# A change to a kernel

A Trainium2 kernel in raw Bass. Each change is traced through the code before it is run; then its result is given, and at the end why.

## The inputs

From the reference program:

~~~python
kernel_name = 'mk_seq_postln_d1_jaxref_r8_f9eae1'
_drawn_inputs = setup_inputs
def setup_inputs(seed: int=0):
    np.random.seed(seed)
    _w = jnp.asarray
    def _L0_attn_setup():
        import jax, jax.numpy as jnp
        import numpy as np
        import math
        B, S, HID = (2, 500, 128)
        H, W, STRIDE = (16, 64, 32)
        D = HID // H
        key = jax.random.key(seed)
        ks = jax.random.split(key, 10)
        std = 0.02
        inp = {'hidden_states': jax.random.normal(ks[0], (B, S, HID), dtype=jnp.float32), 'Wq': jax.random.normal(ks[1], (HID, HID), dtype=jnp.float32) * std, 'bq': jnp.zeros((HID,), dtype=jnp.float32), 'Wk': jax.random.normal(ks[2], (HID, HID), dtype=jnp.float32) * std, 'bk': jnp.zeros((HID,), dtype=jnp.float32), 'Wv': jax.random.normal(ks[3], (HID, HID), dtype=jnp.float32) * std, 'bv': jnp.zeros((HID,), dtype=jnp.float32), 'Wo': jax.random.normal(ks[4], (HID, HID), dtype=jnp.float32) * std, 'bo': jnp.zeros((HID,), dtype=jnp.float32), 'pos_bias': jax.random.normal(ks[5], (H, W, W), dtype=jnp.float32) * std}
        return inp
    _L0_attn_in = _L0_attn_setup()
    def _L0_ffn_setup():
        import jax, jax.numpy as jnp
        import numpy as np
        TOP_K = 2
        key = jax.random.key(seed)
        k0, k1, k2, k3, k4 = jax.random.split(key, 5)
        B, S, D, H, E = (4, 256, 128, 256, 8)
        x = jax.random.normal(k0, (B, S, D), dtype=jnp.float32)
        router_w = jax.random.normal(k1, (E, D), dtype=jnp.float32) * D ** (-0.5)
        w_gate = jax.random.normal(k2, (E, D, H), dtype=jnp.float32) * D ** (-0.5)
        w_up = jax.random.normal(k3, (E, D, H), dtype=jnp.float32) * D ** (-0.5)
        w_down = jax.random.normal(k4, (E, H, D), dtype=jnp.float32) * H ** (-0.5)
        return {'x': x, 'router_w': router_w, 'w_gate': w_gate, 'w_up': w_up, 'w_down': w_down}
    _L0_ffn_in = _L0_ffn_setup()
    _d = {'L0_attn_hidden_states': _L0_attn_in['hidden_states'], 'L0_attn_Wq': _L0_attn_in['Wq'], 'L0_attn_bq': _L0_attn_in['bq'], 'L0_attn_Wk': _L0_attn_in['Wk'], 'L0_attn_bk': _L0_attn_in['bk'], 'L0_attn_Wv': _L0_attn_in['Wv'], 'L0_attn_bv': _L0_attn_in['bv'], 'L0_attn_Wo': _L0_attn_in['Wo'], 'L0_attn_bo': _L0_attn_in['bo'], 'L0_attn_pos_bias': _L0_attn_in['pos_bias'], 'L0_ffn_router_w': _L0_ffn_in['router_w'], 'L0_ffn_w_gate': _L0_ffn_in['w_gate'], 'L0_ffn_w_up': _L0_ffn_in['w_up'], 'L0_ffn_w_down': _L0_ffn_in['w_down']}
    _x0 = _d['L0_attn_hidden_states']
    _d['L0_attn_hidden_states'] = jax.random.normal(jax.random.fold_in(jax.random.key(seed), 1), (32, 256, 128), dtype=_x0.dtype)
    del _x0
    return _d
def setup_inputs(seed=0):
    import zlib
    import numpy as np
    out = dict(_drawn_inputs(seed))
    spreads = {'L0_attn_bq': (0.0, 0.8),
     'L0_attn_bk': (0.0, 2.0),
     'L0_attn_bv': (0.0, 0.1),
     'L0_attn_bo': (0.0, 0.1)}
    factors = {'L0_attn_Wq': 7.716, 'L0_attn_Wk': 7.525, 'L0_attn_pos_bias': 26.638}
    for name, (base, spread) in spreads.items():
        noise = np.random.default_rng([zlib.crc32(name.encode()), seed]).standard_normal(out[name].shape)
        drawn = base * np.exp(spread * noise) if base else spread * noise
        out[name] = jnp.asarray(drawn.astype(out[name].dtype))
    for name, factor in factors.items():
        out[name] = (out[name] * factor).astype(out[name].dtype)
    return out
~~~

## The kernel

This version passes the check below. Parts that the changes do not touch are left out, as marked.

~~~python
from contextlib import ExitStack
import concourse.bass as bass
from concourse import mybir
F32 = mybir.dt.float32
F32R = mybir.dt.float32r
F16 = mybir.dt.float16
BF16 = mybir.dt.bfloat16
U32 = mybir.dt.uint32
I32 = mybir.dt.int32
ALU = mybir.AluOpType
ACT = mybir.ActivationFunctionType
AX_X = mybir.AxisListType.X
P = 128
B, S, DM = 32, 256, 128
H, W, STRIDE = 16, 64, 32
D = DM // H
E, HID = 8, 256
# ... lines 18 to 20 left out
STEPS = B // 2
TOK = 2 * S
TT = TOK // P
CHUNKS = B * S // TOK
N_TOK = B * S
TOP = 2
ROW = DM + 2
# ... lines 28 to 32 left out
G = 4
C = 4
# ... lines 35 to 41 stand in the diff
def place(j, g):
    return 4 * g + j
def build(nc, x, wq, bq, wk, bk, wv, bv, wo, bo, bias, bias_t, rw_t, wg, wu, wd, out):
# ... lines 45 to 47 left out
    results = nc.dram_tensor("results", (TOP * N_TOK + (E + SPARE) * TOK, DM), F32, kind="Internal").ap()
    results_steps = results[0:TOP * N_TOK, :].rearrange("(i t p c) d -> i p t c d", t=TT, p=P, c=TOP)
    x_steps = x.rearrange("b s d -> (b s) d").rearrange("(i t p) d -> i p t d", t=TT, p=P)
    x1_steps = x1_dram.rearrange("(i t p) d -> i p t d", t=TT, p=P)
    out_steps = out.rearrange("b s d -> (b s) d").rearrange("(i t p) d -> i p t d", t=TT, p=P)
    with ExitStack() as ctx:
        def sb(name, shape, dt=F32):
            return ctx.enter_context(nc.sbuf_tensor(name, shape, dt))
        def sem(name):
            return ctx.enter_context(nc.semaphore(name))
        bank = [ctx.enter_context(nc.psum_tensor(f"bank{i}", [P, 512], F32)) for i in range(2)]
        score_ps = ctx.enter_context(nc.psum_tensor("score_ps", [P, 2, 512], F32))
        scoret_ps = ctx.enter_context(nc.psum_tensor("scoret_ps", [P, 2, 512], F32))
        o_ps = ctx.enter_context(nc.psum_tensor("o_ps", [P, 512], F32))
        ctx_ps = ctx.enter_context(nc.psum_tensor("ctx_ps", [P, 512], F32))
        ident = sb("ident", [P, P])
# ... lines 64 to 68 left out
        w_q, w_k, w_v, w_o = (sb(n, [P, P]) for n in ("w_q", "w_k", "w_v", "w_o"))
# ... lines 70 to 78 left out
        rows_sb = sb("rows_sb", [P, TOP, TT, ROW])
# ... lines 80 to 82 left out
        def sb(name, shape, dt=F32):
            return attention.enter_context(nc.sbuf_tensor(name, shape, dt))
        x_sb = sb("x_sb", [P, 2, TT, P])
        xb_sb = sb("xb_sb", [P, 2, TT, P])
        xt_sb = sb("xt_sb", [P, 2, TOK])
        qk_f = sb("qk_f", [P, 2, TOK])
        qk_hl = sb("qk_hl", [P, 2, 2, TOK], F16)
        stack = sb("stack", [P, 2, 2, G, TOK], F16)
# ... lines 91 to 97 stand in the diff
        o_sb = sb("o_sb", [P, 2, 2, 8, D])
        ctxt_sb = sb("ctxt_sb", [P, TOK])
# ... lines 100 to 105 left out
        tri = sb("tri", [P, P], BF16)
        ones = sb("ones", [P, P], BF16)
# ... lines 108 to 121 left out
        logit_ps, chain, neg_done, expo_done = sem("logit_ps"), sem("chain"), sem("neg_done"), sem("expo_done")
# ... lines 123 to 130 left out
        x_in = sem("x_in")
        xt_ps = sem("xt_ps")
        xt_ready = sem("xt_ready")
# ... lines 134 to 147 stand in the diff
        res_done, stats_done, mv_done = sem("res_done"), sem("stats_done"), sem("mv_done")
        ve_done, rstd_done, x1_done, x1_out = sem("ve_done"), sem("rstd_done"), sem("x1_done"), sem("x1_out")
# ... lines 150 to 162 left out
        LINKS = 15
        def after(eng, semaphore, count):
            if not isinstance(count, int) or count > 0:
                eng.wait_ge(semaphore, count)
        def settle(eng):
# ... lines 168 to 173 stand in the diff
            with eng.Fori(1, STEPS // 2 - 2) as t:
                step(2 * t, 0, False, False)
# ... lines 176 to 181 stand in the diff
            nc.gpsimd.wait_ge(rows_made, k + 1)
            settle(nc.gpsimd)
            for c in range(TOP):
                for q in range(TT):
                    n = TT * c + q
                    nc.gpsimd.indirect_dma_start(slots, bass.IndirectOffsetOnAxis(ap=slot_at[:, n:n + 1], axis=0),
                                                 rows_sb[:, c, q, :], None).then_inc(scattered, 16)
        with nc.Block() as block:
            @block.sync
            def _(sp):
# ... lines 192 to 194 left out
                    sp.dma_start(dst[:, :], src.rearrange("(p a) -> p a", a=1)).then_inc(consts_in, 16)
                sp.dma_start(b_o[:, :], bo.rearrange("(a d) -> a d", a=1).to_broadcast([P, DM])).then_inc(consts_in, 16)
# ... lines 197 to 205 stand in the diff
                    for rows in (0, 64):
                        sp.dma_start(prob[rows:rows + 64, n, :], src).then_inc(bias_in, 16)
# ... lines 208 to 238 left out
                    stacks(k, par, 1, t_stacked)
                def weights():
# ... lines 241 to 253 stand in the diff
                    sp.dma_start(x1_steps[k], x1_sb[:, par, :, :]).then_inc(x1_out, 16)
# ... lines 255 to 270 stand in the diff
                load(2, 0)
# ... lines 272 to 278 stand in the diff
                    at = E * REGION + n * TOK
                    sp.dma_start(slots[at:at + TOK, :].rearrange("(t p) c -> p t c", p=P), fill[:, n, :, :]).then_inc(filled, 16)
                all_steps(sp, step)
                store(STEPS - 1, 1)
                sp.wait_ge(x1_out, 16 * STEPS)
            @block.gpsimd
            def _(pool):
                count = [0]
                def link(ins):
                    count[0] += 1
                    ins.then_inc(made, 1)
                    pool.wait_ge(made, count[0])
                link(pool.memset(ident[:, :], 0.0))
                link(pool.affine_select(out=ident[:, :], in_=ident[:, :], compare_op=ALU.not_equal, fill=1.0, base=0,
                                        pattern=[[-1, P]], channel_multiplier=1))
                link(pool.memset(fold_f[:, :], 0.0))
                for base in (0, 64, -64):
                    link(pool.affine_select(out=fold_f[:, :], in_=fold_f[:, :], compare_op=ALU.not_equal, fill=1.0,
                                            base=base, pattern=[[-1, P]], channel_multiplier=1))
                link(pool.tensor_copy(fold[:, :], fold_f[:, :]))
                link(pool.memset(half[:, :], 1.0))
                link(pool.affine_select(out=half[:, :], in_=half[:, :], compare_op=ALU.is_ge, fill=0.0, base=0,
                                        pattern=[[1, P]], channel_multiplier=-64))
                link(pool.affine_select(out=half[:, :], in_=half[:, :], compare_op=ALU.is_ge, fill=0.0, base=63,
# ... lines 303 to 312 stand in the diff
                    for n in range(2):
                        pool.wait_ge(qk_copied, 2 * k + n + 1)
                        settle(pool)
                        pool.tensor_copy(qk_hl[:, n, 0, :], qk_f[:, n, :]).then_inc(halves, 1)
                        pool.wait_ge(halves, 4 * k + 2 * n + 1)
                        pool.tensor_tensor(qk_hl[:, n, 1, :], qk_f[:, n, :], qk_hl[:, n, 0, :], ALU.subtract).then_inc(halves, 1)
                def norm(k, par):
                    pool.wait_ge(mv_done, k + 1)
                    settle(pool)
                    pool.tensor_scalar(ve[:, :], mean_var[:, :, 1], EPS, None, ALU.add).then_inc(ve_done, 1)
# ... lines 323 to 329 stand in the diff
                                                  ALU.subtract, ALU.mult)
                    last.then_inc(x1_done, 1)
                def powers(k):
                    pool.wait_ge(neg_done, k + 1)
# ... lines 334 to 348 stand in the diff
                link(pool.memset(diag[:, :, :, :], 0.0))
                for n, shares in enumerate(SHARES):
# ... lines 351 to 358 left out
                link(pool.affine_select(out=tri[:, :], in_=ones[:, :], compare_op=ALU.is_gt, fill=0.0, base=0,
                                        pattern=[[1, P]], channel_multiplier=-1))
                link(pool.memset(member[:, :, :], 0.0))
                for c in range(TOP):
                    for q in range(TT):
                        link(pool.iota(rows_sb[:, c, q, DM + 1:DM + 2], pattern=[[0, 1]], base=TOP * P * q + c,
                                       channel_multiplier=TOP, allow_small_or_imprecise_dtypes=True))
                link(pool.memset(v_sb[:, :, :, :, :, :], 0.0))
                for a in range(2):
                    for par in range(2):
                        link(pool.memset(v_sb[64 * a:64 * a + 64, par, :, :, a, D:D + 1], 1.0))
# ... lines 370 to 374 left out
                pool.wait_ge(fill_made, 1)
# ... lines 376 to 382 stand in the diff
            @block.scalar
            def _(act):
# ... lines 385 to 387 left out
                def xt_copy(k, par):
                    act.wait_ge(xt_ps, k + 1)
                    after(act, v_ps, 2 * (k - 1))
                    act.copy(xt_sb[:, par, :], bank[1][:, :]).then_inc(xt_ready, 1)
                def qk_copy(k):
                    for n, (b, s) in enumerate(((b_qs, SCALE), (b_k, 1.0))):
                        act.wait_ge(qk_ps, 2 * k + n + 1)
                        after(act, halves, 4 * k - 2 + 2 * n)
                        act.activation(qk_f[:, n, :], bank[n][:, :], ACT.Identity, bias=b[:, :], scale=s).then_inc(qk_copied, 1)
                def v_copy(k, par, n):
                    u0, u1 = ((0, 4), (4, NU))[n]
                    act.wait_ge(v_ps, 2 * k + n + 1)
                    after(act, pv_done, NU * (k - 1))
# ... lines 401 to 411 stand in the diff
                        last = act.copy(rows_sb[:, c, :, 0:DM], x1_sb[:, par, :, :])
                    last.then_inc(rows_made, 1)
                def ctx_copy(k):
                    act.wait_ge(ctx_done, NU * (k + 1))
# ... lines 416 to 423 stand in the diff
                        act.activation(prob[:, (par + u) % 2, :], scoret_ps[:, :, :].rearrange("p b c -> p (b c)"),
# ... lines 425 to 438 stand in the diff
                act.wait_ge(constants, 1)
# ... lines 440 to 447 stand in the diff
                dve.wait_ge(bias_in, 64)
# ... lines 449 to 452 left out
                dve.memset(max_rows[:, :, :], 0.0).then_inc(rows_cleared, 1)
                dve.memset(blocks[:, 1, :, :, :, :], 0.0).then_inc(cleared, 1)
                def maximum(k, par, v, ps=score_ps):
# ... lines 456 to 465 stand in the diff
                    o = o_ps[:, 0:144].rearrange("p (h a d) -> p h a d", h=8, a=2)
                    dve.reciprocal(recip[:, :, :], o[:, :, :, D]).then_inc(recip_done, 1)
                    dve.wait_ge(recip_done, n + 1)
                    after(dve, ctx_done, n - 1)
                    dve.tensor_tensor(o_sb[:, (par + u) % 2, :, :, :].rearrange("p a h d -> p h a d"), o[:, :, :, 0:D],
                                      recip[:, :, :].unsqueeze(3).to_broadcast([P, 8, 2, D]), ALU.mult).then_inc(norm_done, 1)
                def residual(k, par):
                    dve.wait_ge(wo_ps, k + 1)
                    dve.wait_ge(xb_ready, k + 1)
                    after(dve, x1_done, k)
                    dve.tensor_tensor(res[:, :, :], bank[0][:, :].rearrange("p (t d) -> p t d", t=TT), xb_sb[:, par, :, :],
                                      ALU.add).then_inc(res_done, 1)
                    dve.wait_ge(res_done, k + 1)
# ... lines 479 to 486 left out
                def link(ins, k, n):
# ... lines 488 to 497 stand in the diff
                    dve.tensor_scalar(neg_top[:, :].rearrange("p (t c) -> p t c", t=TT), top[:, :, 0:TOP], -1.0, None,
# ... lines 499 to 508 left out
                def gates(k):
# ... lines 510 to 516 left out
                    after(dve, scattered, 16 * TOP * TT * k)
                    settle(dve)
                    last = dve.tensor_tensor(rows_sb[:, :, :, DM], gate2[:, :, :].rearrange("p t c -> p c t"),
                                             ginv[:, :].unsqueeze(1).to_broadcast([P, TOP, TT]), ALU.mult)
                    if not (isinstance(k, int) and k == 0):
                        last = dve.tensor_scalar(rows_sb[:, :, :, DM + 1], rows_sb[:, :, :, DM + 1], float(TOP * TOK), None,
                                                 ALU.add)
                    link(last, k, 11)
# ... lines 525 to 531 stand in the diff
                    for c in range(TOP):
                        last = dve.tensor_tensor(picked[:, c, :, :], pick[:, c, :, :], slot_of[:, :, :], ALU.mult)
                    link(last, k, 13)
                    link(dve.tensor_reduce(slot_f[:, :], picked[:, :, :, :].rearrange("p c t e -> p (c t) e"), AX_X, ALU.add),
# ... lines 536 to 562 stand in the diff
                dve.tensor_copy(fill_at[:, :], counts[:, (STEPS - 1) % 2, :]).then_inc(tables_begun, 1)
                dve.wait_ge(tables_begun, 1)
            @block.tensor
            def _(pe):
                pe.wait_ge(consts_in, 16 * N_CONST)
                pe.wait_ge(first_constants, 1)
# ... lines 569 to 591 stand in the diff
                def logits(k):
                    pe.wait_ge(x1t_ready, k + 1)
                    for t in range(TT):
                        last = pe.matmul(bank[1][:, t * E:(t + 1) * E], x1t_sb[:, t * P:(t + 1) * P], rw_sb[:, :],
                                         start=True, stop=True)
# ... lines 597 to 631 stand in the diff
                    for g in range(G):
                        for a in range(2):
                            t0 = UNITS[u][a]
# ... lines 635 to 639 left out
                def bias_s(k, v, ps=score_ps, behind=0):
                    after(pe, max_done, NU * k + v - behind)
                    for n in range(2):
                        for a in range(2):
                            rows = slice(64 * a, 64 * a + 64)
                            pe.matmul(ps[rows, n, :], fold[:, rows], bias_hl[:, 0, n * 512:n * 512 + 512],
                                      start=True, stop=False, skip_group_check=True)
                def bias_t(i, u):
                    after(pe, exp_done, NU * i + u)
                    for n in range(2):
                        for a in range(2):
                            rows = slice(64 * a, 64 * a + 64)
                            pe.matmul(scoret_ps[rows, n, :], fold[:, rows], bias_hl[:, 1, n * 512:n * 512 + 512],
                                      start=True, stop=False, skip_group_check=True)
                def scores(k, par, v, ps=score_ps):
                    if v == 0:
                        pe.wait_ge(s_stacked, 80 * (k + 1))
                    products(ps, par, v, 0, 1).then_inc(s_ready, 1)
# ... lines 658 to 664 stand in the diff
                            pe.matmul(scoret_ps[rows, n, :], half[:, rows],
                                      max_rows[:, u * H + 8 * n:u * H + 8 * n + 8, :].rearrange("a h q -> a (h q)"),
                                      start=False, stop=False, skip_group_check=True)
                    products(scoret_ps, par, u, 1, 0).then_inc(st_ready, 1)
                def values(i, par, u):
                    n = NU * i + u
                    pe.wait_ge(exp_done, n + 1)
# ... lines 672 to 677 stand in the diff
                        last = pe.matmul(o_ps[rows, cols], prob[:, (par + u) % 2, h * W:(h + 1) * W],
                                         v_sb[:, par, u, h, :, :].rearrange("p a d -> p (a d)"), start=True, stop=True)
                    last.then_inc(pv_done, 1)
                def context(i, par, u):
                    pe.wait_ge(norm_done, NU * i + u + 1)
# ... lines 683 to 685 left out
                    for a in range(2):
                        t0 = UNITS[u][a]
                        for e in range(2):
                            rows = slice(64 * e, 64 * e + 64)
                            last = pe.matmul(ctx_ps[rows, t0:t0 + W],
                                             o_sb[:, (par + u) % 2, a, :, :].rearrange("p h d -> p (h d)"),
                                             diag[:, e, share(t0), :], start=(u == 0 and a == 0), stop=(u == NU - 1),
                                             skip_group_check=True)
# ... lines 694 to 749 stand in the diff
                project_v(0, 0, 0)
                project_v(0, 0, 1)
                pe.wait_ge(dve_made, 2)
# ... lines 753 to 761 stand in the diff
                ranks(STEPS - 1)
        attention.close()
        def sb(name, shape, dt=F32):
            return ctx.enter_context(nc.sbuf_tensor(name, shape, dt))
# ... lines 766 to 770 left out
        over = sb("over", [P, E, CHUNKS])
# ... lines 772 to 789 left out
        with nc.Block() as block:
# ... lines 791 to 803 left out
            def _(sp):
# ... lines 805 to 810 left out
                sp.wait_ge(scattered, 16 * TOP * TT * STEPS)
                sp.wait_ge(tables, 1)
                def load(s, par):
# ... lines 814 to 818 left out
                    sp.dma_start(xin[:, par, :, :],
                                 slots[bass.ds(at, TOK), :].rearrange("(t p) c -> p t c", p=P)).then_inc(load_in[par], 16)
# ... lines 821 to 877 left out
                def link(ins):
                    done[0] += 1
                    ins.then_inc(made_tables, 1)
                    dve.wait_ge(made_tables, done[0])
# ... lines 882 to 1072 left out
    order = np.empty(H, int)
# ... lines 1074 to 1095 left out
~~~

## The check

Each version is built for the chip and then run in the instruction-level simulator with its race detector on. The run must end, and the outputs must be finite and agree with the reference within bounds. A version can fail by a data race, a semaphore race, a deadlock, NaN or inf, wrong values, a read of memory that it has not written, or a refusal by the build. The simulator fills memory that was never written with NaN and refuses most reads of bytes that still belong to an earlier tile. The race detector takes semaphore waits and drains, with what follows from them, as order. Queue order serves between TensorE's matmuls and transposes, except in the row-tile case below; on another engine it does not order a compute instruction's write after an earlier compute instruction's read, whatever the distance. It also counts as data races, when nothing orders them, two engines on one PSUM bank and 32-partition quadrant, reads included; two matmuls from different row tiles of one tiling mode into one bank and quadrant; and two Pool instructions in which different Q7 cores both read or both write the same 16 partitions, the cores being counted from each operand's start partition. A wait on an engine's compute instruction covers its earlier compute instructions. Most reads of SBUF or PSUM bytes last written under another tensor's name are refused, padding included.

## Change 1, to the kernel above

~~~diff
--- before.py
+++ after.py
@@ -35,7 +35,7 @@
 UNITS = [(0, 64), (128, 192), (256, 320), (384, 448), (32, 96), (288, 352), (160, 416)]
 NU = len(UNITS)
 SHARES = [(1.0, 0.5), (0.5, 0.5), (0.5, 1.0 / 3.0), (2.0 / 3.0, 1.0)]
-TURNS = NU + 2
+HALF_UNITS = (4, 3)
 def share(first_token):
     w = (first_token % S) // STRIDE
     return 0 if w == 0 else 3 if w == 6 else 2 if w == 5 else 1
@@ -91,7 +91,7 @@
         blocks = sb("blocks", [P, 2, 2, G, 4, TOK], F16)
         v_sb = sb("v_sb", [P, 2, NU, H, 2, D + 1])
         neg_max = sb("neg_max", [P, 2, NU, H])
-        maxt_sb = sb("maxt_sb", [NU * H, P], BF16)
+        maxt_sb = [sb(f"maxt_sb{n}", [HALF_UNITS[n] * H, P], BF16) for n in range(2)]
         max_rows = sb("max_rows", [P, NU * H, 64], BF16)
         prob = sb("prob", [P, 2, 1024])
         recip = sb("recip", [P, 8, 2])
@@ -134,14 +134,16 @@
         qk_ps, qk_copied = sem("qk_ps"), sem("qk_copied")
         v_ps, v_copied = sem("v_ps"), sem("v_copied")
         halves = sem("halves")
-        xb_ready = sem("xb_ready")
+        xb_in, xb_ready = sem("xb_in"), sem("xb_ready")
         scratched = sem("scratched")
         s_stacked = sem("s_stacked")
         t_stacked = sem("t_stacked")
         cleared = sem("cleared")
         rows_cleared = sem("rows_cleared")
         s_ready, max_done = sem("s_ready"), sem("max_done")
-        maxt_ps, maxt_ready, rows_in = sem("maxt_ps"), sem("maxt_ready"), sem("rows_in")
+        maxt_ps = [sem("maxt_ps0"), sem("maxt_ps1")]
+        maxt_ready = [sem("maxt_ready0"), sem("maxt_ready1")]
+        rows_in = [sem("rows_in0"), sem("rows_in1")]
         st_ready, exp_done, pv_done = sem("st_ready"), sem("exp_done"), sem("pv_done")
         recip_done, norm_done = sem("recip_done"), sem("norm_done")
         ctx_done, ctxt_ready, wo_ps = sem("ctx_done"), sem("ctxt_ready"), sem("wo_ps")
@@ -168,6 +170,8 @@
             eng.nop(nofuse=True)
         def there(k):
             return not isinstance(k, int) or k < STEPS
+        def routed(k):
+            return not isinstance(k, int) or k > 1
         def all_steps(eng, step):
             step(0, 0, True, False)
             step(1, 1, False, False)
@@ -176,6 +180,12 @@
                 step(2 * t + 1, 1, False, False)
             for i in range(STEPS - 4, STEPS):
                 step(i, i % 2, False, i == STEPS - 1)
+        def maxt_at(n):
+            return o_ps[0:HALF_UNITS[n] * H, 144 + n * P:144 + (n + 1) * P]
+        def ranks_at(k):
+            if isinstance(k, int) and k >= STEPS - 2:
+                return score_ps[:, k % 2, 0:(TT + 1) * E]
+            return bank[0][:, 0:(TT + 1) * E]
         def scatter(k):
             nc.gpsimd.wait_ge(chain, LINKS * (k + 1))
             settle(nc.gpsimd)
@@ -197,9 +207,13 @@
                 def load(k, par):
                     after(sp, xt_ps, k)
                     settle(sp)
-                    after(sp, xb_ready, k - 1)
-                    settle(sp)
                     sp.dma_start(x_sb[:, par, :, :], x_steps[k]).then_inc(x_in, 16)
+                def load_residual(k, par):
+                    after(sp, res_done, k - 1)
+                    settle(sp)
+                    after(sp, xb_ready, k)
+                    settle(sp)
+                    sp.dma_start(xb_sb[:, par, :, :], x_steps[k]).then_inc(xb_in, 16)
                 load(0, 0)
                 sp.dma_start(rw_sb[:, :], rw_t).then_inc(rw_in, 16)
                 for n, src in ((0, bias), (1, bias_t)):
@@ -241,13 +255,15 @@
                     sp.dma_start(wgu_sb[:, :, 0:HID], wg.rearrange("e d h -> d e h")).then_inc(w_in, 16)
                     sp.dma_start(wgu_sb[:, :, HID:2 * HID], wu.rearrange("e d h -> d e h")).then_inc(w_in, 16)
                     sp.dma_start(wd_sb[:, :, :, :], wd.rearrange("e (n p) d -> p e n d", p=P)).then_inc(w_in, 16)
-                def rows(k):
-                    after(sp, st_ready, NU * k)
-                    settle(sp)
-                    sp.wait_ge(maxt_ready, k + 1)
-                    settle(sp)
+                def rows(k, n):
+                    after(sp, st_ready, NU * k if n else NU * k - 3)
+                    settle(sp)
+                    sp.wait_ge(maxt_ready[n], k + 1)
+                    settle(sp)
+                    units = slice(4 * n * H, (4 * n + HALF_UNITS[n]) * H)
                     for a in range(2):
-                        sp.dma_start(max_rows[a:a + 1, :, :], maxt_sb[:, 64 * a:64 * a + 64]).then_inc(rows_in, 16)
+                        sp.dma_start(max_rows[a:a + 1, units, :],
+                                     maxt_sb[n][:, 64 * a:64 * a + 64]).then_inc(rows_in[n], 16)
                 def store(k, par):
                     sp.wait_ge(x1_done, k + 1)
                     settle(sp)
@@ -255,16 +271,20 @@
                 def step(i, par, first, last):
                     if there(i + 1):
                         stacks_t(i + 1, 1 - par)
+                    if not first:
+                        rows(i, 1)
                     if there(i + 3):
                         load(i + 3, 1 - par)
-                    if not first:
-                        store(i - 1, 1 - par)
                     if there(i + 2):
                         halves_out(i + 2, par)
                         stacks_s(i + 2, par)
                     if there(i + 1):
-                        rows(i + 1)
+                        load_residual(i + 1, 1 - par)
+                        rows(i + 1, 0)
+                    if not first:
+                        store(i - 1, 1 - par)
                 load(1, 1)
+                load_residual(0, 0)
                 halves_out(0, 0)
                 stacks_s(0, 0)
                 stacks_t(0, 0)
@@ -272,7 +292,8 @@
                 halves_out(1, 1)
                 stacks_s(1, 1)
                 sp.wait_ge(rows_cleared, 1)
-                rows(0)
+                rows(0, 0)
+                rows(0, 1)
                 weights()
                 sp.wait_ge(fill_made, 2)
                 for n in range(SPARE):
@@ -303,10 +324,9 @@
                                         pattern=[[-1, P]], channel_multiplier=64))
                 pool.memset(minus_half[:, :], -0.5).then_inc(first_constants, 1)
                 def add_bias(k, par):
-                    pool.wait_ge(x_in, 16 * (k + 1))
-                    after(pool, res_done, k - 1)
+                    pool.wait_ge(xb_in, 16 * (k + 1))
                     settle(pool)
-                    pool.tensor_tensor(xb_sb[:, par, :, :], x_sb[:, par, :, :],
+                    pool.tensor_tensor(xb_sb[:, par, :, :], xb_sb[:, par, :, :],
                                        b_o[:, :].unsqueeze(1).to_broadcast([P, TT, P]), ALU.add).then_inc(xb_ready, 1)
                 def split(k):
                     after(pool, scratched, 16 * 2 * C * k)
@@ -323,7 +343,7 @@
                     pool.wait_ge(ve_done, k + 1)
                     pool.tensor_tensor(rstd[:, :], ve[:, :], minus_half[:, :], ALU.pow).then_inc(rstd_done, 1)
                     pool.wait_ge(rstd_done, k + 1)
-                    after(pool, x1_out, 16 * k)
+                    after(pool, x1_out, 16 * (k - 1))
                     settle(pool)
                     for t in range(TT):
                         last = pool.tensor_scalar(x1_sb[:, par, t, :], res[:, t, :], mean_var[:, t, 0:1], rstd[:, t:t + 1],
@@ -334,15 +354,16 @@
                     settle(pool)
                     pool.tensor_tensor(expo[:, :], euler[:, :], neg_top[:, :], ALU.pow).then_inc(expo_done, 1)
                 def step(i, par, first, last):
+                    if routed(i):
+                        powers(i - 2)
+                    if there(i + 2):
+                        split(i + 2)
                     if not first:
                         norm(i - 1, 1 - par)
                     if there(i + 1):
                         add_bias(i + 1, 1 - par)
-                    if there(i + 2):
-                        split(i + 2)
-                    if not first:
-                        powers(i - 1)
-                        scatter(i - 1)
+                    if routed(i):
+                        scatter(i - 2)
                 pool.wait_ge(first_constants, 1)
                 pool.wait_ge(consts_in, 16 * N_CONST)
                 split(0)
@@ -376,7 +397,9 @@
                 pool.iota(fill[:, :, :, DM + 1], pattern=[[TOK, E], [P, TT]], base=TOP * N_TOK + E * TOK, channel_multiplier=1,
                           allow_small_or_imprecise_dtypes=True).then_inc(fill_made, 1)
                 all_steps(pool, step)
+                powers(STEPS - 2)
                 norm(STEPS - 1, 1)
+                scatter(STEPS - 2)
                 powers(STEPS - 1)
                 pool.wait_ge(filled, 16 * SPARE)
                 pool.tensor_scalar(fill[:, :, :, DM + 1], fill[:, :, :, DM + 1], -float(E * TOK), None, ALU.add).then_inc(fill_made, 1)
@@ -401,11 +424,14 @@
                     for a in range(2):
                         rows = slice(64 * a, 64 * a + 64)
                         last = act.copy(v_sb[rows, par, u0:u1, :, a, 0:D],
-                                        bank[n][rows, 0:(u1 - u0) * P].rearrange("p (u h d) -> p u h d", h=H, d=D))
+                                        bank[1 - n][rows, 0:(u1 - u0) * P].rearrange("p (u h d) -> p u h d", h=H, d=D))
                     last.then_inc(v_copied, 1)
-                def x1_copy(k, par):
+                def x1_copy(k):
                     act.wait_ge(x1t_ps, k + 1)
                     act.copy(x1t_sb[:, :], bank[1][:, :]).then_inc(x1t_ready, 1)
+                def rows_copy(k, par):
+                    act.wait_ge(x1_done, k + 1)
+                    settle(act)
                     after(act, scattered, 16 * TOP * TT * k)
                     settle(act)
                     for c in range(TOP):
@@ -416,8 +442,6 @@
                     after(act, wo_ps, k)
                     act.activation(ctxt_sb[:, :], ctx_ps[:, :], ACT.Identity, bias=b_v[:, :], scale=1.0).then_inc(ctxt_ready, 1)
                 def step(i, par, first, last):
-                    if not first:
-                        ctx_copy(i - 1)
                     for u in range(NU):
                         act.wait_ge(st_ready, NU * i + u + 1)
                         after(act, pv_done, NU * i + u - 1)
@@ -425,14 +449,18 @@
                                        ACT.Exp).then_inc(exp_done, 1)
                         if u == 0 and there(i + 2):
                             xt_copy(i + 2, par)
+                        if u == 1 and not first:
+                            ctx_copy(i - 1)
                         if u == 1 and there(i + 2):
                             qk_copy(i + 2)
-                        if u == 2 and there(i + 1):
+                        if u == 3 and there(i + 1):
                             v_copy(i + 1, 1 - par, 0)
-                        if u == 4 and not first:
-                            x1_copy(i - 1, 1 - par)
-                    if there(i + 1):
-                        v_copy(i + 1, 1 - par, 1)
+                        if u == 4 and there(i + 1):
+                            v_copy(i + 1, 1 - par, 1)
+                        if u == 4 and routed(i):
+                            rows_copy(i - 2, par)
+                        if u == 5 and not first:
+                            x1_copy(i - 1)
                 for k in range(2):
                     xt_copy(k, k)
                     qk_copy(k)
@@ -440,8 +468,10 @@
                 v_copy(0, 0, 0)
                 v_copy(0, 0, 1)
                 all_steps(act, step)
+                rows_copy(STEPS - 2, 0)
                 ctx_copy(STEPS - 1)
-                x1_copy(STEPS - 1, 1)
+                x1_copy(STEPS - 1)
+                rows_copy(STEPS - 1, 1)
             @block.vector
             def _(dve):
                 dve.memset(blocks[:, 0, :, :, :, :], 0.0).then_inc(cleared, 1)
@@ -456,10 +486,10 @@
                     dve.wait_ge(s_ready, NU * k + v + 1)
                     dve.tensor_reduce(neg_max[:, par, v, :], ps[:, :, :].rearrange("p b (h k) -> p (b h) k", k=W),
                                       AX_X, ALU.max, negate=True).then_inc(max_done, 1)
-                def max_copy(k):
-                    dve.wait_ge(maxt_ps, k + 1)
-                    after(dve, rows_in, 32 * k)
-                    dve.tensor_copy(maxt_sb[:, :], bank[0][0:NU * H, 0:P]).then_inc(maxt_ready, 1)
+                def max_copy(k, n):
+                    dve.wait_ge(maxt_ps[n], k + 1)
+                    after(dve, rows_in[n], 32 * k)
+                    dve.tensor_copy(maxt_sb[n][:, :], maxt_at(n)).then_inc(maxt_ready[n], 1)
                 def normalise(i, par, u):
                     n = NU * i + u
                     dve.wait_ge(pv_done, n + 1)
@@ -488,10 +518,11 @@
                     ins.then_inc(chain, 1)
                     dve.wait_ge(chain, LINKS * k + n)
                     settle(dve)
-                def top_two(k):
+                def logit_copy(k):
                     dve.wait_ge(logit_ps, k + 1)
                     settle(dve)
                     link(dve.tensor_copy(logit[:, :, :], bank[1][:, 0:TT * E].rearrange("p (t e) -> p t e", t=TT)), k, 1)
+                def top_two(k):
                     for t in range(TT):
                         last = dve.max(top[:, t, :], logit[:, t, :])
                     link(last, k, 2)
@@ -525,7 +556,7 @@
                 def places(k, par):
                     dve.wait_ge(rank_ps, k + 1)
                     settle(dve)
-                    ranks = bank[0][:, 256:256 + (TT + 1) * E].rearrange("p (t e) -> p t e", t=TT + 1)
+                    ranks = ranks_at(k).rearrange("p (t e) -> p t e", t=TT + 1)
                     dve.tensor_tensor(slot_of[:, :, :], ranks[:, 0:TT, :],
                                       counts[:, 1 - par, :].unsqueeze(1).to_broadcast([P, TT, E]), ALU.add)
                     link(dve.tensor_tensor(counts[:, par, :], ranks[:, TT, :], counts[:, 1 - par, :], ALU.add), k, 12)
@@ -536,27 +567,38 @@
                          k, 14)
                     link(dve.tensor_copy(slot_at[:, :], slot_f[:, :]), k, 15)
                 def step(i, par, first, last):
-                    for u in range(TURNS):
+                    for u in range(NU):
+                        if u == 0 and routed(i):
+                            logit_copy(i - 2)
+                        if u == 6 and routed(i):
+                            places(i - 2, par)
                         if there(i + 1):
-                            if u < NU:
-                                maximum(i + 1, 1 - par, u)
-                            if u == NU:
-                                max_copy(i + 1)
+                            maximum(i + 1, 1 - par, u)
                         if u == 0 and not first:
+                            normalise(i - 1, 1 - par, NU - 1)
+                            max_copy(i, 1)
+                        if u >= 1:
+                            normalise(i, par, u - 1)
+                        if u == 0 and routed(i):
+                            top_two(i - 2)
+                        if u == 2 and not first:
                             residual(i - 1, 1 - par)
-                        if u == 7 and not first:
-                            gates(i - 1)
-                        if 1 <= u <= NU:
-                            normalise(i, par, u - 1)
-                        if u == 5 and not first:
-                            top_two(i - 1)
-                        if u == 8 and not first:
-                            places(i - 1, 1 - par)
+                        if u == 4 and there(i + 1):
+                            max_copy(i + 1, 0)
+                        if u == 4 and routed(i):
+                            gates(i - 2)
                 for v in range(NU):
                     maximum(0, 0, v, (score_ps, scoret_ps)[v % 2])
-                max_copy(0)
+                max_copy(0, 0)
+                max_copy(0, 1)
                 all_steps(dve, step)
+                normalise(STEPS - 1, 1, NU - 1)
+                logit_copy(STEPS - 2)
+                top_two(STEPS - 2)
                 residual(STEPS - 1, 1)
+                gates(STEPS - 2)
+                places(STEPS - 2, 0)
+                logit_copy(STEPS - 1)
                 top_two(STEPS - 1)
                 gates(STEPS - 1)
                 places(STEPS - 1, 1)
@@ -569,23 +611,29 @@
                 pe.wait_ge(rw_in, 16)
                 def turn_x(k, par):
                     pe.wait_ge(x_in, 16 * (k + 1))
-                    after(pe, qk_copied, 2 * k)
-                    after(pe, v_copied, 2 * (k - 1))
+                    if isinstance(k, int) and k < 2:
+                        after(pe, qk_copied, 2 * k)
+                    elif isinstance(k, int) and k < 4:
+                        pe.wait_ge(v_copied, 2 * k - 3)
+                    else:
+                        pe.wait_ge(chain, LINKS * (k - 4) + 1)
                     for t in range(TT):
                         last = pe.transpose(bank[1][:, t * P:(t + 1) * P], x_sb[:, par, t, :], ident[:, :])
                     last.then_inc(xt_ps, 1)
                 def project_qk(k, par):
-                    after(pe, maxt_ready, k - 1)
-                    after(pe, res_done, k - 2)
+                    if isinstance(k, int) and k < 2:
+                        after(pe, qk_copied, 2 * k)
+                    else:
+                        pe.wait_ge(v_copied, 2 * (k - 1))
                     pe.wait_ge(xt_ready, k + 1)
                     for n, w in enumerate((w_q, w_k)):
                         pe.matmul(bank[n][:, :], w[:, :], xt_sb[:, par, :], start=True, stop=True).then_inc(qk_ps, 1)
                 def turn_x1(k, par):
                     pe.wait_ge(x1_done, k + 1)
-                    if there(k + 3):
-                        pe.wait_ge(qk_copied, 2 * (k + 4))
+                    if there(k + 2):
+                        pe.wait_ge(v_copied, 2 * (k + 2) + 1)
                     else:
-                        pe.wait_ge(v_copied, min(2 * (k + 2), 2 * STEPS))
+                        pe.wait_ge(chain, LINKS * (k - 1) + 1)
                     for t in range(TT):
                         last = pe.transpose(bank[1][:, t * P:(t + 1) * P], x1_sb[:, par, t, :], ident[:, :])
                     last.then_inc(x1t_ps, 1)
@@ -597,35 +645,37 @@
                     last.then_inc(logit_ps, 1)
                 def ranks(k):
                     pe.wait_ge(chain, LINKS * k + 6)
-                    pe.wait_ge(res_done, k + 1)
-                    if there(k + 2):
-                        pe.wait_ge(maxt_ready, k + 3)
-                    width = (TT + 1) * E
+                    if there(k + 3):
+                        pe.wait_ge(v_copied, 2 * (k + 4))
+                    else:
+                        pe.wait_ge(res_done, STEPS - 1)
                     m = member[:, :, :].rearrange("p t e -> p (t e)")
-                    pe.matmul(bank[0][:, 256:256 + width], tri[:, :], m, start=True, stop=False, skip_group_check=True)
+                    out_ps = ranks_at(k)
+                    pe.matmul(out_ps, tri[:, :], m, start=True, stop=False, skip_group_check=True)
                     for b in range(1, TT + 1):
-                        last = pe.matmul(bank[0][:, 256 + b * E:256 + width], ones[:, :], m[:, 0:width - b * E],
+                        last = pe.matmul(out_ps[:, b * E:(TT + 1) * E], ones[:, :], m[:, 0:(TT + 1 - b) * E],
                                          start=False, stop=True, skip_group_check=True)
                     last.then_inc(rank_ps, 1)
                 def project_v(k, par, n):
-                    if n == 1 and not (isinstance(k, int) and k < 2):
-                        pe.wait_ge(chain, LINKS * (k - 2) + 1)
-                    if isinstance(k, int) and k == STEPS - 1:
-                        if n == 0:
+                    if n == 0:
+                        if there(k + 1):
+                            pe.wait_ge(qk_copied, 2 * (k + 2))
+                        else:
+                            pe.wait_ge(chain, LINKS * (k - 3) + 1)
+                    else:
+                        if isinstance(k, int) and k < 2:
+                            pe.wait_ge(qk_copied, 2 * k + 3)
+                        else:
                             pe.wait_ge(res_done, k - 1)
-                        else:
-                            pe.wait_ge(v_copied, 2 * k)
-                    else:
-                        pe.wait_ge(qk_copied, 2 * (k + 1) + n + 1)
                     u0, u1 = ((0, 4), (4, NU))[n]
                     for u in range(u0, u1):
                         a, b = UNITS[u]
                         cols = slice((u - u0) * P, (u - u0 + 1) * P)
                         if b == a + W:
-                            last = pe.matmul(bank[n][:, cols], xt_sb[:, par, a:a + P], w_v[:, :], start=True, stop=True)
+                            last = pe.matmul(bank[1 - n][:, cols], xt_sb[:, par, a:a + P], w_v[:, :], start=True, stop=True)
                         else:
                             for r, t0 in ((0, a), (W, b)):
-                                last = pe.matmul(bank[n][r:r + W, cols], xt_sb[:, par, t0:t0 + W], w_v[:, :],
+                                last = pe.matmul(bank[1 - n][r:r + W, cols], xt_sb[:, par, t0:t0 + W], w_v[:, :],
                                                  start=True, stop=True)
                     last.then_inc(v_ps, 1)
                 def products(ps, par, u, a_of, b_of):
@@ -658,7 +708,9 @@
                 def scores_t(i, par, u):
                     if u == 0:
                         pe.wait_ge(t_stacked, 80 * (i + 1))
-                        pe.wait_ge(rows_in, 32 * (i + 1))
+                        pe.wait_ge(rows_in[0], 32 * (i + 1))
+                    if u == 4:
+                        pe.wait_ge(rows_in[1], 32 * (i + 1))
                     for n in range(2):
                         for a in range(2):
                             rows = slice(64 * a, 64 * a + 64)
@@ -672,6 +724,10 @@
                     if u == 0:
                         pe.wait_ge(v_copied, 2 * (i + 1))
                     after(pe, norm_done, n)
+                    if u == 0:
+                        pe.wait_ge(maxt_ready[1], i + 1)
+                    if u == 4:
+                        pe.wait_ge(maxt_ready[0], min(i + 2, STEPS) if isinstance(i, int) else i + 2)
                     for h in range(H):
                         rows = slice(64 * (h % 2), 64 * (h % 2) + 64)
                         cols = slice(18 * (h // 2), 18 * (h // 2) + 18)
@@ -694,56 +750,57 @@
                     last.then_inc(ctx_done, 1)
                 def project_out(k):
                     pe.wait_ge(ctxt_ready, k + 1)
-                    if there(k + 1):
-                        pe.wait_ge(maxt_ready, k + 2)
-                    after(pe, chain, LINKS * (k - 1) + 12)
+                    if there(k + 3):
+                        pe.wait_ge(qk_copied, 2 * (k + 3) + 1)
+                    else:
+                        pe.wait_ge(chain, LINKS * (k - 2) + 12)
                     for t in range(TT):
                         last = pe.matmul(bank[0][:, t * P:(t + 1) * P], ctxt_sb[:, t * P:(t + 1) * P], w_o[:, :],
                                          start=True, stop=True)
                     last.then_inc(wo_ps, 1)
-                def turn_maxima(k, par):
-                    pe.wait_ge(max_done, NU * (k + 1))
-                    pe.wait_ge(v_copied, 2 * k + 1)
-                    pe.transpose(bank[0][0:NU * H, 0:P], neg_max[:, par, :, :].rearrange("p u h -> p (u h)"),
-                                 ident[:, :]).then_inc(maxt_ps, 1)
+                def turn_maxima(k, par, n, before):
+                    pe.wait_ge(max_done, NU * k + (NU if n else 4))
+                    after(pe, maxt_ready[n], k)
+                    settle(pe)
+                    after(pe, norm_done, before)
+                    settle(pe)
+                    units = slice(4 * n, 4 * n + HALF_UNITS[n])
+                    pe.transpose(maxt_at(n), neg_max[:, par, units, :].rearrange("p u h -> p (u h)"),
+                                 ident[:, :]).then_inc(maxt_ps[n], 1)
                 def step(i, par, first, last):
-                    for u in range(TURNS):
-                        if u < NU:
-                            if u or first:
-                                bias_t(i, u)
-                            scores_t(i, par, u)
-                            if there(i + 1):
-                                if u or first:
-                                    bias_s(i + 1, u)
-                                scores(i + 1, 1 - par, u)
-                        if u == 0:
-                            if not first:
-                                project_out(i - 1)
-                            if there(i + 2):
-                                turn_x(i + 2, par)
-                        if u == NU and there(i + 1):
-                            turn_maxima(i + 1, 1 - par)
-                            project_v(i + 1, 1 - par, 1)
-                        if u == NU + 1:
-                            if there(i + 1):
-                                bias_t(i + 1, 0)
-                            if there(i + 2):
-                                bias_s(i + 2, 0)
+                    for u in range(NU):
+                        bias_t(i, u)
+                        scores_t(i, par, u)
+                        if there(i + 1):
+                            bias_s(i + 1, u)
+                            scores(i + 1, 1 - par, u)
+                        if u < 2 and not first:
+                            context(i - 1, 1 - par, NU - 2 + u)
+                        if u == 0 and not first:
+                            turn_maxima(i, par, 1, NU * i - 1)
+                            values(i - 1, 1 - par, NU - 1)
                         if u >= 2:
                             context(i, par, u - 2)
-                        if 1 <= u <= NU:
+                        if u == 4 and there(i + 1):
+                            turn_maxima(i + 1, 1 - par, 0, NU * i + 3)
+                        if u >= 1:
                             values(i, par, u - 1)
+                        if u == 0 and there(i + 2):
+                            turn_x(i + 2, par)
                         if u == 1 and there(i + 2):
                             project_qk(i + 2, par)
-                        if u == 2 and there(i + 1):
+                        if u == 2 and not first:
+                            project_out(i - 1)
+                        if u == 3 and there(i + 1):
                             project_v(i + 1, 1 - par, 0)
-                        if not first:
-                            if u == 4:
-                                turn_x1(i - 1, 1 - par)
-                            if u == 5:
-                                logits(i - 1)
-                            if u == 7:
-                                ranks(i - 1)
+                        if u == 4 and there(i + 1):
+                            project_v(i + 1, 1 - par, 1)
+                        if u == 5 and not first:
+                            turn_x1(i - 1, 1 - par)
+                        if u == 5 and routed(i):
+                            ranks(i - 2)
+                        if u == 6 and not first:
+                            logits(i - 1)
                 for k in range(2):
                     turn_x(k, k)
                     project_qk(k, k)
@@ -753,9 +810,15 @@
                 for v in range(NU):
                     bias_s(0, v, (score_ps, scoret_ps)[v % 2], 1)
                     scores(0, 0, v, (score_ps, scoret_ps)[v % 2])
-                turn_maxima(0, 0)
+                turn_maxima(0, 0, 0, 0)
+                pe.wait_ge(maxt_ready[0], 1)
+                turn_maxima(0, 0, 1, 0)
                 pe.wait_ge(constants, 1)
                 all_steps(pe, step)
+                context(STEPS - 1, 1, NU - 2)
+                values(STEPS - 1, 1, NU - 1)
+                ranks(STEPS - 2)
+                context(STEPS - 1, 1, NU - 1)
                 project_out(STEPS - 1)
                 turn_x1(STEPS - 1, 1)
                 logits(STEPS - 1)
~~~

### Trace

1. Hunks in order.
- `TURNS` goes and `HALF_UNITS = (4, 3)` arrives. `maxt_sb` becomes two tiles of 64 and 48 partitions.
- Semaphores: `xb_in` is new; `maxt_ps`, `maxt_ready` and `rows_in` become pairs.
- `routed`, `maxt_at` (o_ps columns 144:272 and 272:400) and `ranks_at` (bank[0] columns 0:40, or score_ps for the last two steps) are new.
- SP: `load` loses its xb_ready wait; `load_residual` is new; `rows(k, n)` is halved; `store` moves last.
- Pool: `add_bias` works in place; norm waits x1_out 16*(k-1); powers and scatter run two steps late.
- ACT: `v_copy` reads bank[1-n]; `rows_copy` is separate.
- DVE: the last normalise moves into the next step; routing is two steps late.
- PE: waits are rewritten; the last two contexts and the last values move into the next step; `ranks` is moved.

2. Can `turn_maxima` write o_ps columns while DVE reads that bank? At step i, u=0 it waits norm_done NU*i-1, so every normalise through unit 5 of step i-1 is finished. The last earlier `values` was unit 5 of step i-1, issued at u=6. DVE's other o_ps read is max_copy(i-1+1, 0), from u=4 of step i-1. The second call waits maxt_ready[1] >= i, and that max_copy(i,0) precedes normalise NU*i-1 on DVE. `values` then waits `maxt_ready[1], i + 1` only under its u == 0, while the call after turn_maxima(i,…,1) is values(i-1, 6).

3. For values(i-1, 6), n = NU*(i-1)+6 and the wait is norm_done n = NU*i-1. Nothing there waits for max_copy(i, 1). DVE at u=0 of step i runs normalise(i-1, 6) and then max_copy(i, 1). normalise needs pv_done from values(i-1, 6), so max_copy reads o_ps after that matmul group. PE's next o_ps write is values(i, 0), which waits maxt_ready[1] >= i+1. The transpose and values are both PE. DVE reads only after pv_done, which covers the transpose. That is ordered.

4. Is the bank shared across row tiles? `values` uses 128 contraction rows, and the transpose uses K=128, so they have one row tile. The output of turn_maxima 1 has 48 partitions starting at partition 0. Both use start=True, clearing bits only, and nothing accumulates there.

5. Half 0 at step i, u=4: the wait norm_done NU*i+3 covers normalise units 0..2. The last values was unit 2, at u=3. values(i,3) follows and writes o_ps. DVE at u=4 runs maximum(i+1,4), normalise(i,3), max_copy(i+1,0). normalise waits pv_done for unit 3, so the read follows. Then values(i,4), whose u==4, waits maxt_ready[0] >= i+2. The count is max_copy(0..i+1) = i+2. At the last step min(i+2, STEPS)=16 was reached at step 14. It also needs max_done NU*(i+1)+4, from maximum(i+1, 0..3), done by DVE before u=4. PE issued those scores at u<=3. No cycle.

6. Prologue: turn_maxima(0,0,0,0) waits max_done 4, then pe waits maxt_ready[0] 1, then half 1 waits max_done 7. DVE runs maxima 0..6, then both copies. In step 0, values(0,0) waits maxt_ready[1] >= 1. Good.

7. First trip, PE step 0: bias_t(0,0) waits exp_done 0 through `after`, but the prologue used scoret_ps for odd maxima. turn_maxima half 1 waited max_done 7, and PE is in order, so scoret_ps is free. bias_s(1,0) waits max_done 7. ACT at u=0 waits st_ready, exps, then xt_copy(2,0).

8. PE step i, u=0 order: bias_t, scores_t(i,0) needs rows_in[0] 32(i+1); bias_s(i+1,0), scores(i+1,0); context(i-1,5) needs norm_done NU*(i-1)+6; turn_maxima 1; values(i-1,6) needs exp_done NU*i; turn_x(i+2). DVE: step i-1, u=6 runs normalise(i-1,5); step i, u=0 runs logit_copy(i-2), maximum(i+1,0). logit_ps i-1 came from PE step i-1, u=6 logits(i-2). That is available. context(i-1,6) at u=1 needs the last normalise. ctx_copy(i-1) on ACT at u==1 needs it, and context(i,0) at u=2 overwrites ctx_ps. The lines before it, 683 to 685, are left out and presumably hold the ctxt_ready wait.

9. rows(i,1) on SP: it waits st_ready NU*i, every scores_t of step i-1. But is max_rows for units 4..6 needed then? scores_t(i,4) waits rows_in[1] 32(i+1). maxt_ready[1] i+1 comes from max_copy(i,1) at u=0. rows(i+1,0) waits st_ready NU*(i+1)-3 = NU*i+4, so scores_t(i,3) is finished. SP reads `maxt_sb`, and max_copy waits rows_in 32k. That closes WAR. The two DMAs of one half read all partitions and write separate rows.

10. SP order at step i: stacks_t(i+1), rows(i,1), load(i+3), halves_out(i+2), stacks_s(i+2), load_residual(i+1), rows(i+1,0), store(i-1). stacks_t(i+1) presumably waits for stack space tied to a printed-out count; its body is left out. load(i+3) needs xt_ps i+3, turn_x(i+2) at PE step i, u=0. halves_out(i+2) needs qk copies at u=1. load_residual(i+1) needs res_done i, from residual(i-1) at DVE u=2, and xb_ready i+1, from add_bias(i). Pool issued add_bias(i) in step i-1. PE u=2 project_out(i-1) needs ctx_copy at u=1. scores_t(i,4) needs only rows(i,1). No cycle.

11. Is load_residual's overwritten parity free? xb_sb[1-par] was read by residual(i-1), finished by res_done >= i. Step 0: load_residual(1,1) waits xb_ready 1. Each DMA total on xb_in is serialised by xb_ready: add_bias(k-1) waited xb_in 16k. load(k) waits xt_ps k, but its slot was read by turn_x(k-2); only PE reads x_sb now. x_in DMAs: load(k+1) after xt_ps k+1 shows load(k) landed. load(1,1) waits xt_ps 1.

12. Pool step i: powers(i-2) needs neg_done i-1, in DVE's top_two(i-2) at u=0, before gates at u=4. split(i+2) needs qk_copied 2(i+2)+1. norm(i-1) needs mv_done i from u=2. x1_out 16*(k-1), for k=i-1: slot par was last stored by store(k-2), total 16(k-1). Can x1_out 16*(k-1) be met by different DMAs? store(k-1) cannot start before x1_done k, and norm(k-1) has already run by then, so store(k-1) may be in flight while this wait is pending.

13. Is the x1_out count then ambiguous? At norm(k), the value 16*(k-1) should mean store(k-2) finished. store(k-1) is issued on SP after store(k-2) with only x1_done k between them. norm(k-1) waited just 16*(k-2). So both stores k-2 and k-1 may be in flight together on one semaphore, and 16 engines' increments can mix: the count 16*(k-1) can be met by partial increments of both. Does another SP wait order them? Between the stores SP waits st_ready, maxt_ready, xt_ps, res_done and xb_ready, among others; none names x1_out. Formerly norm(k) waited 16*k, so store k-1 landed before x1_done k+1, and one store was in flight at a time. `load_residual` waits res_done; `res_done` comes from DVE's residual, which waits x1_done k, not x1_out.

14. Could another chain imply that store(k-2) landed before store(k-1)? norm(k-1) increments x1_done k after x1_out 16*(k-2), covering store(k-3) only. No printed engine other than Pool and SP's tail waits on x1_out. The Trainium skill page "DMA: Bandwidth & Descriptors" says two DMAs in flight sharing a semaphore let a wait pass before the earlier one lands. The first such wait is norm(2), for x1_out >= 16, with store(0) and store(1) possibly outstanding. store(1) waits x1_done 2, norm(1), whose x1_out wait is for 16*0 and so is met at once.

15. Does that race show at norm(2)? Pool's wait for 16 comes after rstd_done 3, while store(1) may be issued earlier: the increments of store(0) and store(1) are unordered, so different increments can meet the wait. The x1_sb slot overwrite would then race too, as a consequence.

16. Other shared counts: `rows_in[n]` takes two DMAs but every wait is at 32 multiples, and max_copy's wait orders the next pair. `scattered` is eight DMAs, with waits at whole groups before the next.

17. Remaining places: turn_x(k>=4) waits chain LINKS*(k-4)+1, logit_copy(k-4), which frees bank[1] at step k-2, u=0. project_qk's v_copied 2(k-1) covers v_copy(k-2,1) in bank[0]; v_copied precedes ranks, though places(k-5) also reads bank[0] columns 0:40. places runs at DVE u=6 of the preceding step, before its maximum(…,6), whose max_done bias_s(k-1,0) awaits. ranks_at's score_ps use for k=14 follows all maxima; for k=15 it uses bank 1. rows_copy(i-2, par) precedes the norm that rewrites x1_sb[par], norm(i), through step i+1's chain: norm(i) needs res_done for i, from project_out(i), whose ctx_copy(i) follows rows_copy on ACT. turn_x1(i-1) at u=5 waits v_copied 2(i+1)+1, the bank[1] half. These close.

18. The weightiest finding is x1_out: norm's loosened wait now admits two stores in flight on a single counter, met first at step 3. Whether the checker flags it depends on nothing left out except an unseen x1_out wait. The forecast is a semaphore race; the competing outcome is a pass if some unseen chain orders the stores.

Verdict before the run: it fails with a semaphore race (chance of passing: 27 in 100).

### Result

The version failed with a data race.

~~~text
RaceCondition: Single-core race (core 0)
WRITE(results) without proper synchronization with prior op WRITE(results) that updates result_out1 to 96, but this WRITE only waited on result_out1 >= 64. Both are SDMA packets (numbered per (queue, engine) ring, over the whole run, in the order their producers registered them): prior is packet #141 on SWDGE queue 0 (qPoolDynamic) engine 9; current is packet #142 on SWDGE queue 0 (qPoolDynamic) engine 8: different SDMA engines of one queue, and nothing but a waited semaphore orders packets across engines. Remedy: wait the earlier DMA's semaphore before issuing the later one, or keep every pac [cut]
Prior Instruction I-6881 :  PL DMACopy out=[dt.float32@results_set:[[128, 24064], [1, 128]]] in=[dt.float32@scaled_sb_set+640:[[1024, 128], [1, 128]], dt.uint32@result_at1_set+1:[[4, 128], [1, 1]], R[Pool_last_index_6879]] queue=qPoolDynamic mode=Copy oob_is_err=True cce_op=AluOpType.bypass single_packet=False ant_dge_precooked=False  update:S[result_out1]+=16
Current Instruction I-6884 :  PL DMACopy out=[dt.float32@results_set:[[128, 24064], [1, 128]]] in=[dt.float32@scaled_sb_set+768:[[1024, 128], [1, 128]], dt.uint32@result_at1_set+2:[[4, 128], [1, 1]], R[Pool_last_index_6882]] queue=qPoolDynamic mode=Copy oob_is_err=True cce_op=AluOpType.bypass single_packet=False ant_dge_precooked=False  update:S[result_out1]+=16
~~~

## Trying a fix

The prior results write raises result_out1 to 96; the current one waited only for 64, likely enough for distinct rows. The message is cut. Two indirect writes naming one row are likely, since `gates` shifts row numbers. Routing now starts with `gates(i - 2)` at i = 2, inside `Fori`, so k = 0 is an expression and `isinstance(k, int) and k == 0` fails. TOP * TOK = 1024 is added once too often; step 15 names rows 16384 to 17407, entering the fill rows that start at TOP * N_TOK = 16384. A repair must make k = 0 an integer: peeling steps 2 and 3 does, without touching the iota. Separately, trace steps 13 to 15 leave stores unordered on `x1_out`; a wait in `store` mends that.

~~~diff
--- before.py
+++ after.py
@@ -176,5 +176,7 @@
             step(0, 0, True, False)
             step(1, 1, False, False)
-            with eng.Fori(1, STEPS // 2 - 2) as t:
+            step(2, 0, False, False)
+            step(3, 1, False, False)
+            with eng.Fori(2, STEPS // 2 - 2) as t:
                 step(2 * t, 0, False, False)
                 step(2 * t + 1, 1, False, False)
@@ -267,4 +269,6 @@
                 def store(k, par):
                     sp.wait_ge(x1_done, k + 1)
+                    settle(sp)
+                    after(sp, x1_out, 16 * k)
                     settle(sp)
                     sp.dma_start(x1_steps[k], x1_sb[:, par, :, :]).then_inc(x1_out, 16)
~~~

With steps 2 and 3 unrolled, `gates(0)` skips its addition, and step 15 ends at row 16383, below the fill rows. The loop still covers steps 4 to 11. Each store now follows the landing of the one before, which was already issued, so no cycle arises. The remaining risks are a left-out helper that treats integer steps differently and a second fault in the expert phase that the early stop hid; both look small. Chance of passing: 86 in 100.

The patched version passed the check.

The run confirms the peel: chunk 0 meets an integer again, curing the index fault; steps 2 and 3 leave the loop. It was not run on a chip. That duplicated rows collided rests on left-out scatter lines. "leave stores unordered" does not hold: later SP transfers, whose full counts are waited for before the slot is rewritten, cover the store that reads it. The `store` wait, never tested alone, adds more order than needed. A repair need not make `k = 0` an integer either: in change 1 every call of `gates` adds, so an iota base lower by `TOP * TOK` would serve too.

## Why change 1 failed

The deciding rule is the code's: a Python `isinstance` test cannot see a loop variable's first value. Before the change, `gates(i - 1)` met chunk 0 in the unrolled `step(1, 1, False, False)`, where k was an integer. A chip would be harmed too: result rows 0 to 1023 would receive no token. The skill's DMA page also says that nothing orders DMAs across engines.

The trace in hindsight. No step read the body of `gates`; step 12 only named its place, "before gates at u=4". Step 1 noted only "routing is two steps late", and nobody asked which k in the moved calls is still a Python integer.

Steps 13 to 15 and 18 are false where they find a race on `x1_out`; the failing run reported `results` instead. Step 14 asked which waits name `x1_out` and missed other chains. For `norm(2)`, SP issues `load_residual(3, 1)` after `store(0, 0)`, and `add_bias(3, 1)` waits for its full count before `norm(2)`. By the Trainium skill's DMA page, each engine's increment follows that engine's earlier writes, and both transfers have 128 partitions, so all 16 engines take part. Store 0 has landed, and the slot is free. Its increments do not mix with those of store 1 either: before `store(1, 1)`, SP's `rows(3, 0)` waits for `maxt_ready[0]`, whose transpose PE issues after `scores_t(2, 0, 4)` has waited for both DMAs of `rows(2, 1)`, issued after `store(0, 0)` and spread over 16 engines by their 48 rows. For `norm(15)` there is no later load; there `scores_t(15, 1, 4)`, ahead of `project_out(15)` on PE, waits for `rows(15, 1)`, issued after `store(13, 1)`. The patched version passed with a further wait in `store`, so its pass alone settles nothing here. Step 17's "These close" ended a list that had left out the destination column of `rows_sb`.

To carry over. When a change moves calls between loop steps, list every `isinstance(k, int)` test in the moved functions, including unedited ones, and check whether a value that the test singles out now falls inside `Fori`, where k is symbolic.
